# A change to a kernel

A Trainium2 kernel in raw Bass. Each change is traced through the code before it is run; then its result is given, and at the end why.

## The inputs

The reference program's inputs, by name, type and shape:

~~~text
x: float32 [1250, 768]
src: int32 [20000]
dst: int32 [20000]
edge_weight1: float32 [20000, 1]
L0_gnn_W_ah: float32 [768, 768]
L0_gnn_b_ah: float32 [768]
L0_gnn_W0: float32 [768, 768]
L0_gnn_a_src0: float32 [4, 192]
L0_gnn_a_dst0: float32 [4, 192]
L0_gnn_b0: float32 [768]
L0_gnn_W1: float32 [768, 768]
L0_gnn_a_src1: float32 [4, 192]
L0_gnn_a_dst1: float32 [4, 192]
L0_gnn_b1: float32 [768]
L0_gnn_W2: float32 [768, 768]
L0_gnn_a_src2: float32 [4, 192]
L0_gnn_a_dst2: float32 [4, 192]
L0_gnn_b2: float32 [768]
L0_gnn_W_out: float32 [2304, 768]
L0_gnn_b_out: float32 [768]
L0_mix_W_qkv: float32 [2304, 768]
L0_mix_W_proj: float32 [768, 768]
L0_mix_b_proj: float32 [768]
L0_ffn_Wd: float32 [64, 768]
L0_ffn_Wg: float32 [4, 64]
L0_ffn_We: float32 [4, 64, 64]
L0_ffn_be: float32 [4, 64]
L0_ffn_Wu: float32 [768, 64]
L0_ffn_gamma: float32 [768]
~~~

## The kernel

This version passes the check below. Parts that the changes do not touch are left out, as marked.

~~~python
from contextlib import ExitStack
import concourse.bass as bass
from concourse import mybir
F32 = mybir.dt.float32
F32R = mybir.dt.float32r
BF16 = mybir.dt.bfloat16
FP16 = mybir.dt.float16
I16 = mybir.dt.int16
I32 = mybir.dt.int32
U8 = mybir.dt.uint8
ALU = mybir.AluOpType
ACT = mybir.ActivationFunctionType
AX = mybir.AxisListType
N = 1250
P = 125
NT = N // P
D = 768
KT = D // 128
LAYERS = 3
HL = 4
C = D // HL
HEADS = LAYERS * HL
PAIRS = HEADS // 2
PC = 2 * C
PK = PC // 128
E = 20000
ET = E // P
CE = 4
CHUNKS = ET // CE
R = 64
EX = 4
CLS = 5
EPS = 1e-5
SLOPE = 0.2
def whole(n):
    return -(-n // 32) * 32
ROW = 4 * N
X1_AT = whole(2 * NT * N)
MASK_AT = whole(X1_AT + KT * ROW)
XN_AT = whole(MASK_AT + NT * N)
XL_AT = whole(XN_AT + KT * ROW)
STAGE_AT = whole(XL_AT + KT * ROW)
ACC_AT = MASK_AT + 4 * 3008
ARENA = 201600
CH = [(0, 418), (418, 416), (834, 416)]
DH = 64
class Counter:
    def __init__(self, engine, sem):
        self.engine, self.sem, self.n = engine, sem, 0
    def done(self, instruction):
        self.n += 1
        instruction.then_inc(self.sem, 1)
        self.engine.wait_ge(self.sem, self.n)
def split_matmul(nc, psum, stationary, moving, first, last):
    (s_high, s_low), (m_high, m_low) = stationary, moving
    nc.tensor.matmul(psum, s_high, m_high, start=first, stop=False)
    nc.tensor.matmul(psum, s_high, m_low, start=False, stop=False)
    return nc.tensor.matmul(psum, s_low, m_high, start=False, stop=last)
def build(nc, x, src_t, dst_t, dst_c, w_ah, b_ah, w_gat, a_gat, w_pair, b_gat, w_out, b_out,
          w_qkv, w_proj, b_proj, w_down, w_route, b_exp, w_up, gamma, out):
    def scratch(name, shape):
        return nc.dram_tensor("scratch_" + name, shape, F32, kind="Internal").ap()
    dram_ends = scratch("ends", (CHUNKS, 2))
    dram_a, dram_low = scratch("a", (HEADS, N)), scratch("low", (HEADS, 1))
    dram_uv = scratch("uv", (2 * HEADS, N))
    dram_y = scratch("y", (PAIRS, 128, N))
    dram_res = scratch("res", (NT, P, D))
    ctx = ExitStack()
    with ctx:
        def sb(name, shape, dt=F32):
            return ctx.enter_context(nc.sbuf_tensor(name, shape, dt))
        base = -(-nc.sbuf_base // 32) * 32
        sb("arena", [128, ARENA // 4])
        def at(name, offset, shape, dt=F32):
            return nc.alloc_sbuf_tensor_at(name, shape, dt, offset=base + offset)
        cnt = at("cnt", 0, [P, NT, N], I16)
        x1T = at("x1T", X1_AT, [128, KT, N])
        mask = at("mask", MASK_AT, [P, NT, N], U8)
        xnh = at("xnh", XN_AT, [128, KT, N], F32R)
        xnl = at("xnl", XL_AT, [128, KT, N], F32R)
        acc = at("acc", ACC_AT, [P, NT, D])
        ident = sb("ident", [128, 128])
        identb = sb("identb", [128, 128], BF16)
        ones = sb("ones", [128, DH])
        ab = sb("ab", [P, NT, 2 * HEADS])
        acol = sb("acol", [P, HEADS, NT])
        ncol = sb("ncol", [P, HEADS, NT])
        bah = sb("bah", [128, KT])
        uv = sb("uv", [P, NT, 2 * HEADS])
        reach_row = sb("reach_row", [1, NT * 2], I32)
        psum = ctx.enter_context(nc.psum_tensor("psum", [128, 8 * 512], F32))
        def bank(b):
            return psum[:, 512 * b:512 * (b + 1)]
        front(nc, locals())
        attention(nc, locals())
        projection(nc, locals())
        convolutions(nc, locals())
        adapter(nc, locals())
def front(nc, g):
    at, x1T, cnt, mask, xnh, xnl, ab, acol, ncol = (g[k] for k in "at x1T cnt mask xnh xnl ab acol ncol".split())
    ident, identb, ones, bank, psum = (g[k] for k in "ident identb ones bank psum".split())
    with ExitStack() as ctx:
        def sb(name, shape, dt=F32):
            return ctx.enter_context(nc.sbuf_tensor(name, shape, dt))
# ... lines 105 to 113 stand in the diff
        node_i = at("node_i", STAGE_AT + 12064, [P, N], I32)
        node_id = at("node_id", STAGE_AT + 17088, [P, N], FP16)
        some = [at(f"some{i}", STAGE_AT + 19616 + 2528 * i, [P, N], BF16) for i in range(2)]
        aT = at("aT", STAGE_AT + 24672, [HEADS, N])
        WS = STAGE_AT + 30720
        w_raw = [at(f"wah_raw{i}", WS + 3072 * i, [128, KT, 128]) for i in range(2)]
        w_high = [at(f"wah_high{i}", WS + 3072 * (2 + i), [128, KT, 128], F32R) for i in range(2)]
        w_low = [at(f"wah_low{i}", WS + 3072 * (4 + i), [128, KT, 128], F32R) for i in range(2)]
        chunk_i = at("chunk_i", MASK_AT, [CHUNKS, CE * P], I32)
        chunk_f = at("chunk_f", MASK_AT + 2048, [CHUNKS, CE * P])
        wa = sb("wa", [128, KT, 2 * HEADS])
        spare = sb("spare", [1, 1])
        low = sb("low_a", [HEADS, 1])
        src_i, dst_i = sb("src_i", [P, ET], I32), sb("dst_i", [P, ET], I32)
        src_f, dst_f = sb("src_f", [P, ET]), sb("dst_f", [P, ET])
        ends = sb("ends", [CHUNKS, 2])
        ends_bc = sb("ends_bc", [NT, CHUNKS, 2])
        start_i, start = sb("start_i", [NT, 1], I32), sb("start", [NT, 2])
        chunk_no_i, chunk_no = sb("chunk_no_i", [NT, CHUNKS], I32), sb("chunk_no", [NT, CHUNKS])
        in_reach = sb("in_reach", [NT, CHUNKS])
        reach_f, reach = sb("reach_f", [NT, 2]), sb("reach", [NT, 2], I32)
        stats = sb("stats", [P, 2, 2, 6])
        moments = sb("moments", [P, NT, 2])
# ... lines 137 to 146 stand in the diff
        eps_ready, ends_ready, ends_in = sem("eps_ready"), sem("ends_ready"), sem("ends_in")
        node_ready, var_ready, std_ready = sem("node_ready"), sem("var_ready"), sem("std_ready")
# ... lines 149 to 160 stand in the diff
            sp.wait_ge(ends_ready, 1)
# ... lines 162 to 177 stand in the diff
            sp.wait_ge(scores_out, 32)
            sp.wait_ge(bias_in, 16)
        @block.gpsimd
        def _(pool):
            own = Counter(pool, pool_own)
            nc.gpsimd.iota(start_i[:, :], pattern=[[0, 1]], base=0, channel_multiplier=P).then_inc(const_ready, 1)
            nc.gpsimd.iota(chunk_no_i[:, :], pattern=[[1, CHUNKS]], base=0, channel_multiplier=0).then_inc(const_ready, 1)
            own.done(nc.gpsimd.memset(ident[:, :], 0.0))
            nc.gpsimd.affine_select(out=ident[:, :], in_=ident[:, :], compare_op=ALU.not_equal, fill=1.0,
                                    base=0, pattern=[[-1, 128]], channel_multiplier=1).then_inc(const_ready, 1)
            pool.wait_ge(const_ready, 3)
            nc.gpsimd.tensor_copy(identb[:, :], ident[:, :]).then_inc(const_ready, 1)
            nc.gpsimd.memset(ones[:, :], 1.0).then_inc(const_ready, 1)
            for o in range(KT):
                pool.wait_ge(high_ready, o + 1)
                if o >= 2:
# ... lines 194 to 200 stand in the diff
        def _(dve):
            own = Counter(dve, dve_own)
            nc.vector.memset(eps[:, :], EPS).then_inc(eps_ready, 1)
            def statistics(t):
                dve.wait_ge(x_in[t], 16)
                nc.vector.bn_stats(stats[:, t % 2, 0, :], xN[:, t, 0:D // 2]).then_inc(dve_own, 1)
                own.n += 1
                own.done(nc.vector.bn_stats(stats[:, t % 2, 1, :], xN[:, t, D // 2:D]))
                nc.vector.bn_aggr(moments[:, t, :], stats[:, t % 2, :, :]).then_inc(var_ready, 1)
            def low_part(i):
                t, half = i // 2, i % 2
                dve.wait_ge(xt_free, i + 1)
                part = (slice(None), slice(3 * half, 3 * half + 3), slice(t * P, (t + 1) * P))
                nc.vector.tensor_tensor(xnl[part], bank(i % 4)[:, 0:3 * P].rearrange("p (k n) -> p k n", k=3),
                                        xnh[part].bitcast(F32), ALU.subtract).then_inc(xl_ready, 1)
            statistics(0)
            for t in range(NT):
                if t + 1 < NT:
                    statistics(t + 1)
                if t >= 1:
                    low_part(2 * t - 2)
                    low_part(2 * t - 1)
                dve.wait_ge(std_ready, t + 1)
                own.done(nc.vector.reciprocal(rstd[:, t:t + 1], std[:, t:t + 1]))
                nc.vector.tensor_scalar(xN[:, t, :], xN[:, t, :], moments[:, t, 0:1], rstd[:, t:t + 1],
                                        ALU.subtract, ALU.mult).then_inc(xn_ready, 1)
                if t == 2:
                    dve.wait_ge(edges_in, 48)
                    own.done(nc.vector.tensor_copy(chunk_f[:, :], chunk_i[:, :]))
                    own.done(nc.vector.tensor_copy(src_f[:, :], src_i[:, :]))
                    own.done(nc.vector.tensor_copy(dst_f[:, :], dst_i[:, :]))
                    own.done(nc.vector.tensor_reduce(ends[:, 0:1], chunk_f[:, :], axis=AX.X, op=ALU.min))
                    nc.vector.tensor_reduce(ends[:, 1:2], chunk_f[:, :], axis=AX.X, op=ALU.max).then_inc(ends_ready, 1)
            low_part(2 * NT - 2)
            low_part(2 * NT - 1)
            dve.wait_ge(const_ready, 2)
            own.done(nc.vector.tensor_copy(start[:, 0:1], start_i[:, :]))
            own.done(nc.vector.tensor_scalar(start[:, 1:2], start[:, 0:1], float(P), None, ALU.add))
            own.done(nc.vector.tensor_copy(chunk_no[:, :], chunk_no_i[:, :]))
            dve.wait_ge(ends_in, 32)
            own.done(nc.vector.tensor_scalar(in_reach[:, :], ends_bc[:, :, 0], start[:, 1:2], None, ALU.is_lt))
            own.done(nc.vector.scalar_tensor_tensor(in_reach[:, :], ends_bc[:, :, 1], start[:, 0:1], in_reach[:, :],
                                                    op0=ALU.is_ge, op1=ALU.mult))
            far = float(2 * CHUNKS)
            own.done(nc.vector.tensor_scalar(in_reach[:, :], in_reach[:, :], -1.0, -far, ALU.add, ALU.mult))
            own.done(nc.vector.tensor_tensor(ends_bc[:, :, 0], chunk_no[:, :], in_reach[:, :], ALU.add))
            own.done(nc.vector.tensor_tensor(ends_bc[:, :, 1], chunk_no[:, :], in_reach[:, :], ALU.subtract))
            own.done(nc.vector.tensor_reduce(reach_f[:, 0:1], ends_bc[:, :, 0], axis=AX.X, op=ALU.min))
            own.done(nc.vector.tensor_reduce(reach_f[:, 1:2], ends_bc[:, :, 1], axis=AX.X, op=ALU.max))
            own.done(nc.vector.tensor_scalar(reach_f[:, 0:1], reach_f[:, 0:1], float(CHUNKS - 1), None, ALU.min))
# ... lines 251 to 271 stand in the diff
            dve.wait_ge(reach_in, 16)
            units = dve.alloc_register("dve_units")
            dve.reg_mov(units, 0)
            with dve.Fori(0, NT) as it:
                first = dve.value_load(g["reach_row"][0:1, bass.ds(2 * it, 1)], min_val=0, max_val=CHUNKS - 1)
                final = dve.value_load(g["reach_row"][0:1, bass.ds(2 * it + 1, 1)], min_val=1, max_val=CHUNKS)
                with dve.Fori(first, final) as c:
                    for e in range(CE):
                        dve.reg_add(units, units, 1)
                        dve.wait_ge(hot_free, dve.snap(units))
                        nc.vector.tensor_scalar(hot_dst[:, e, 0:P], node_id[:, bass.ds(it * P, P)],
                                                dst_f[:, bass.ds(c * CE + e, 1)], None, ALU.is_equal)\
                            .then_inc(hot_ready, 1)
                        nc.vector.tensor_scalar(hot_src[:, e, :], node_id[:, :], src_f[:, bass.ds(c * CE + e, 1)],
                                                None, ALU.is_equal).then_inc(hot_ready, 1)
            for j in range(NT):
                dve.wait_ge(cnt_free, 1 + 4 * NT)
# ... lines 289 to 294 stand in the diff
            own.done(nc.vector.tensor_scalar(ncol[:, :, :], acol[:, :, :], SLOPE - 1.0, None, ALU.mult))
        @block.scalar
        def _(act):
            def deviation(t):
                act.wait_ge(var_ready, t + 1)
                nc.scalar.activation(std[:, t:t + 1], moments[:, t, 1:2], ACT.Sqrt, bias=eps[:, :]).then_inc(std_ready, 1)
            act.wait_ge(eps_ready, 1)
            deviation(0)
            for i in range(2 * NT):
                t, half = i // 2, i % 2
                if half == 0 and t + 1 < NT:
                    deviation(t + 1)
                act.wait_ge(xt_full, i + 1)
                nc.scalar.activation(xnh[:, 3 * half:3 * half + 3, t * P:(t + 1) * P],
                                     bank(i % 4)[:, 0:3 * P].rearrange("p (k n) -> p k n", k=3), ACT.Copy)\
                    .then_inc(xt_free, 1)
            def high_part(o):
                act.wait_ge(raw_in[o % 2], 16 * (o // 2 + 1))
                if o >= 2:
                    act.wait_ge(x1_full, 3 * (o - 1))
                nc.scalar.activation(w_high[o % 2][:, :, :], w_raw[o % 2][:, :, :], ACT.Copy).then_inc(high_ready, 1)
            high_part(0)
            high_part(1)
            act.wait_ge(bias_in, 16)
            for i in range(KT * 3):
                o, (c0, n) = i // 3, CH[i % 3]
                if i % 3 == 0 and 1 <= o < KT - 1:
                    high_part(o + 1)
                act.wait_ge(x1_full, i + 1)
                nc.scalar.activation(x1T[:, o, c0:c0 + n], bank(4 + i % 3)[:, 0:n], ACT.Relu,
                                     bias=g["bah"][:, o:o + 1]).then_inc(x1_free, 1)
# ... lines 326 to 332 stand in the diff
            act.sem_inc(cnt_free, 1)
            with act.Fori(0, NT) as it:
                act.wait_ge(cnt_full, it + 1)
                nc.scalar.activation(spare[:, :], eps[0:1, :], ACT.Copy).then_inc(cnt_free, 1)
                for b, tiles in enumerate((4, 4, 2)):
                    nc.scalar.activation(cnt[:, 4 * b:4 * b + tiles, bass.ds(it * P, P)],
                                         bank(b)[0:P, 0:128 * tiles].rearrange("p (j n) -> p j n", n=128)[:, :, 0:P],
                                         ACT.Copy).then_inc(cnt_free, 1)
            for i in range(2 * NT):
                j, half = i // 2, i % 2
                act.wait_ge(some_full, i + 1)
                nc.scalar.activation(mask[:, 5 * half:5 * half + 5, j * P:(j + 1) * P],
                                     bank(3 + i % 4)[0:P, :].bitcast(BF16)[:, 0:640].rearrange("p (t n) -> p t n", n=128)[:, :, 0:P],
                                     ACT.Copy).then_inc(some_free, 1)
        @block.tensor
        def _(pe):
            pe.wait_ge(const_ready, 5)
            for i in range(2 * NT):
                t, half = i // 2, i % 2
                if not half:
                    pe.wait_ge(xn_ready, t + 1)
                if i >= 4:
                    pe.wait_ge(xl_ready, i - 3)
                for k in range(3):
                    f = 3 * half + k
                    last = nc.tensor.transpose(bank(i % 4)[:, k * P:(k + 1) * P], xN[:, t, f * 128:(f + 1) * 128],
                                               ident[0:P, 0:P])
                last.then_inc(xt_full, 1)
            pe.wait_ge(xl_ready, 2 * NT)
            for i in range(KT * 3):
                o, (c0, n) = i // 3, CH[i % 3]
                if i % 3 == 0:
                    pe.wait_ge(low_ready, o + 1)
                if i >= 3:
                    pe.wait_ge(x1_free, i - 2)
                for k in range(KT):
                    last = split_matmul(nc, bank(4 + i % 3)[:, 0:n], (w_high[o % 2][:, k, :], w_low[o % 2][:, k, :]),
# ... lines 370 to 376 stand in the diff
                                            x1T[:, k, t * P:(t + 1) * P], wa[:, k, :], start=k == 0, stop=k == KT - 1)
            last.then_inc(ab_full, 1)
            for i, (c0, n) in enumerate(CH):
                for k in range(KT):
                    last = nc.tensor.matmul(bank(4 + i)[0:HEADS, 0:n], wa[:, k, 0:HEADS], x1T[:, k, c0:c0 + n],
                                            start=k == 0, stop=k == KT - 1)
                last.then_inc(at_full, 1)
            pe.wait_ge(node_ready, 2)
            pe.wait_ge(reach_in, 16)
            units = pe.alloc_register("pe_units")
            pe.reg_mov(units, 0)
            with pe.Fori(0, NT) as it:
                pe.wait_ge(cnt_free, 4 * it + 1)
                for b, n in enumerate((512, 512, 256)):
                    nc.tensor.matmul(bank(b)[0:P, 0:n], zero[:, 0:P], zero[:, 0:n], start=True,
                                     stop=False, skip_group_check=True)
                first = pe.value_load(g["reach_row"][0:1, bass.ds(2 * it, 1)], min_val=0, max_val=CHUNKS - 1)
                final = pe.value_load(g["reach_row"][0:1, bass.ds(2 * it + 1, 1)], min_val=1, max_val=CHUNKS)
                with pe.Fori(first, final) as c:
                    for e in range(CE):
                        pe.reg_add(units, units, 2)
                        pe.wait_ge(hot_ready, pe.snap(units))
                        for j in range(NT):
                            last = nc.tensor.matmul(psum[0:P, 128 * j:128 * j + P], hot_src[:, e, j * P:(j + 1) * P],
                                                    hot_dst[:, e, 0:P], start=False, stop=False, skip_group_check=True)
                        last.then_inc(hot_free, 1)
                nc.tensor.matmul(psum[0:P, bass.ds(it * 128, P)], identb[0:P, 0:P], identb[0:P, 0:P], start=False,
                                 stop=True, skip_group_check=True).then_inc(cnt_full, 1)
            for i in range(2 * NT):
                j, half = i // 2, i % 2
                if not half:
                    pe.wait_ge(some_ready, j + 1)
                if i >= 4:
                    pe.wait_ge(some_free, i - 3)
                if i < 4:
                    pe.wait_ge(at_ready, len(CH))
                for k in range(5):
                    t = 5 * half + k
                    last = nc.tensor.transpose(bank(3 + i % 4)[0:P, :].bitcast(BF16)[:, 128 * k:128 * k + P],
                                               some[j % 2][:, t * P:(t + 1) * P], identb[0:P, 0:P])
                last.then_inc(some_full, 1)
def attention(nc, g):
    at, xnh, xnl, mask, ab, uv, ident, ones, bank = (g[k] for k in "at xnh xnl mask ab uv ident ones bank".split())
    with ExitStack() as ctx:
        def sb(name, shape, dt=F32):
            return ctx.enter_context(nc.sbuf_tensor(name, shape, dt))
        def sem(name):
            return ctx.enter_context(nc.semaphore(name))
        S = STAGE_AT
        w_raw = at("wq_raw", S, [128, KT, 384])
        w_high = at("wq_high", S + 9216, [128, KT, 384], F32R)
        w_low = at("wq_low", S + 18432, [128, KT, 384], F32R)
        kf = at("kf", S + 27648, [P, NT, 128])
        vf = at("vf", S + 32768, [P, NT, 129])
        qf = at("qf", S + 37952, [128, N])
        ke = at("ke", S + 42976, [P, 2, 2, 128])
        qe = [at(f"qe{i}", S + 45024 + 1696 * i, [128, 418]) for i in range(2)]
        den = at("den", S + 48416, [128, 418])
        y = at("y", S + 50112, [128, N])
        junk = at("junk", S + 55136, [P, N], BF16)
        arow = [at(f"arow{i}", S + 57664 + 5024 * i, [P, N]) for i in range(2)]
        uvT = at("uvT", S + 57664, [2 * HEADS, N])
        kvb, ksb = sb("kvb", [128, 128]), sb("ksb", [128, 128])
        ksum = sb("ksum", [128, 1])
        amax = sb("amax", [P, HEADS, NT])
        head_amax = sb("head_amax", [P, 2, NT])
        spare = sb("spare2", [1, 1])
        low = sb("low", [P, HEADS])
        m = sb("m", [P, NT, HEADS])
        arow_in = [sem(f"arow_in{i}") for i in range(2)]
        (raw_in, low_in, kv_high, kv_low, q_high, q_low_w, kv_full, k_exp, k_ready, q_full,
         q_exp, q_ready, acc_full, kvb_ready, num_full, y_ready, y_out, head_max, uv_ready, uvt_full, uvt_ready,
         uv_out, dve_own, zeroed, ones_col) = (sem(s) for s in (
             "raw_in low_in kv_high kv_low q_high q_low_w kv_full k_exp k_ready q_full "
             "q_exp q_ready acc_full kvb_ready num_full y_ready y_out head_max uv_ready uvt_full uvt_ready uv_out "
             "attn_own zeroed ones_col").split())
        block = ctx.enter_context(nc.Block())
        KG = NT // 2
        ND = [(6, 7), (5, 2), (6, 7)]
        @block.sync
        def _(sp):
            sp.dma_start(low[:, :], g["dram_low"].rearrange("h a -> (h a)").partition_broadcast(P)).then_inc(low_in, 16)
# ... lines 459 to 471 left out
        def _(pool):
# ... lines 473 to 475 left out
            def low_parts(part, high, low_sem, n):
                pool.wait_ge(high, n)
                nc.gpsimd.tensor_tensor(w_low[:, :, part], w_raw[:, :, part], w_high[:, :, part].bitcast(F32),
                                        ALU.subtract).then_inc(low_sem, 1)
# ... lines 480 to 489 left out
        def _(dve):
# ... lines 491 to 494 left out
            with dve.Fori(0, PAIRS) as i:
# ... lines 496 to 519 left out
                def q_features(c):
                    c0, n = CH[c]
# ... lines 522 to 527 left out
                for c, (c0, n) in enumerate(CH):
# ... lines 529 to 540 left out
                for c, (c0, n) in enumerate(CH):
# ... lines 542 to 551 left out
            own.done(nc.vector.tensor_tensor(uv[:, :, 0:HEADS], mx, low[:, :].unsqueeze(1).to_broadcast([P, NT, HEADS]), ALU.add))
# ... lines 553 to 555 left out
            own.done(nc.vector.tensor_tensor(uv[:, :, 0:HEADS], b_, m[:, :, :], ALU.subtract))
            nc.vector.scalar_tensor_tensor(uv[:, :, HEADS:2 * HEADS], b_, SLOPE, m[:, :, :],
                                           op0=ALU.mult, op1=ALU.subtract).then_inc(uv_ready, 1)
        @block.scalar
        def _(act):
# ... lines 561 to 567 left out
            with act.Fori(0, PAIRS) as i:
# ... lines 569 to 576 left out
                for c, (c0, n) in enumerate(CH):
# ... lines 578 to 588 left out
        def _(pe):
# ... lines 590 to 592 left out
            with pe.Fori(0, PAIRS) as i:
# ... lines 594 to 607 left out
                for c, (c0, n) in enumerate(CH):
# ... lines 609 to 619 left out
                for c, (c0, n) in enumerate(CH):
# ... lines 621 to 629 left out
            for b, (t0, n) in enumerate(((0, 4), (4, 4), (8, 2))):
                for t in range(n):
                    last = nc.tensor.transpose(bank(b)[0:2 * HEADS, 128 * t:128 * t + P], uv[:, t0 + t, :], ident[0:P, 0:P])
                last.then_inc(uvt_full, 1)
def projection(nc, g):
    at, bank = g["at"], g["bank"]
    with ExitStack() as ctx:
        def sem(name):
            return ctx.enter_context(nc.semaphore(name))
        yh = at("yh", XN_AT, [128, KT, N], F32R)
        yl = at("yl", XL_AT, [128, KT, N], F32R)
        wh = at("wproj_high", STAGE_AT, [128, KT, D], F32R)
        wl = at("wproj_low", STAGE_AT + 18432, [128, KT, D], F32R)
        S = STAGE_AT + 36864
        w_raw = [at(f"wproj_raw{i}", S + 3072 * i, [128, D]) for i in range(2)]
        y_raw = [at(f"y_raw{i}", S + 6144 + 5024 * i, [128, N]) for i in range(2)]
        xt = [at(f"xt{i}", S + 16192 + 3072 * i, [P, D]) for i in range(3)]
        bp = at("bp", S + 25408, [P, D])
        y_in = [sem(f"y_in{i}") for i in range(2)]
        w_in = [sem(f"wproj_in{i}") for i in range(2)]
        x_in = [sem(f"xt_in{i}") for i in range(3)]
        res_out = [sem(f"res_out{i}") for i in range(3)]
        bp_in, wh_ready, wl_ready, yh_ready, yl_ready, xb_ready, p_full, p_free = (
            sem(s) for s in "bp_in wph_ready wpl_ready yh_ready yl_ready xb_ready p_full p_free".split())
        block = ctx.enter_context(nc.Block())
        @block.sync
        def _(sp):
# ... lines 657 to 662 left out
            sp.dma_start(bp[:, :], g["b_proj"].partition_broadcast(P)).then_inc(bp_in, 16)
# ... lines 664 to 674 left out
        def _(pool):
            for k in range(KT):
                pool.wait_ge(wh_ready, k + 1)
                nc.gpsimd.tensor_tensor(wl[:, k, :], w_raw[k % 2][:, :], wh[:, k, :].bitcast(F32), ALU.subtract)\
# ... lines 679 to 691 left out
        def _(dve):
            for k in range(KT):
                dve.wait_ge(yh_ready, k + 1)
                nc.vector.tensor_tensor(yl[:, k, :], y_raw[k % 2][:, :], yh[:, k, :].bitcast(F32), ALU.subtract)\
                    .then_inc(yl_ready, 1)
            for t in range(NT):
                dve.wait_ge(xb_ready, t + 1)
                for half in range(2):
                    i, c = 2 * t + half, slice(384 * half, 384 * (half + 1))
# ... lines 701 to 704 left out
        def _(pe):
            for k in range(KT):
                pe.wait_ge(yl_ready, k + 1)
                pe.wait_ge(wl_ready, k + 1)
                for i in range(8):
                    t, c = i // 2, slice(384 * (i % 2), 384 * (i % 2 + 1))
                    nodes = slice(t * P, (t + 1) * P)
                    last = split_matmul(nc, bank(i)[0:P, 0:384], (yh[:, k, nodes], yl[:, k, nodes]),
                                        (wh[:, k, c], wl[:, k, c]), k == 0, k == KT - 1)
                    if k == KT - 1:
                        last.then_inc(p_full, 1)
            for i in range(8, 2 * NT):
# ... lines 717 to 719 left out
                for k in range(KT):
                    last = split_matmul(nc, bank(i % 8)[0:P, 0:384], (yh[:, k, nodes], yl[:, k, nodes]),
                                        (wh[:, k, c], wl[:, k, c]), k == 0, k == KT - 1)
                last.then_inc(p_full, 1)
def convolutions(nc, g):
    at, acc, x1T, cnt, acol, ncol, ident, bank = (g[k] for k in "at acc x1T cnt acol ncol ident bank".split())
    with ExitStack() as ctx:
        def sb(name, shape, dt=F32):
            return ctx.enter_context(nc.sbuf_tensor(name, shape, dt))
        def sem(name):
            return ctx.enter_context(nc.semaphore(name))
        RING = 4
        LEAD = 2
        x1h = [at(f"x1h{i}", MASK_AT + 3008 * i, [128, KT, P], F32R) for i in range(2)]
        x1l = [at(f"x1l{i}", MASK_AT + 3008 * (2 + i), [128, KT, P], F32R) for i in range(2)]
        S = ACC_AT + 4 * NT * D
# ... lines 736 to 745 left out
        woh, wol = (at(n, S + 85280 + 9216 * i, [128, PK, D], F32R) for i, n in enumerate(("woh", "wol")))
        a_pair, b_pair = sb("a_pair", [P, 2, NT]), sb("b_pair", [P, PC])
        total = sb("total", [P, 5, 2])
        (raw_in, row_in, bias_in, bias_used, acc_in, ones_col, wh_ready, wl_ready, xh_ready, xl_ready, h_full, h_ready,
         pair_ready, z_ready, e_ready, prob_ready, prob_free, sum_full, g_ready, t_full, t_high, t_ready, o_full, o_free,
         total_own) = (sem(s) for s in (
             "raw_in row_in bias_in bias_used acc_in h_ones wh_ready wl_ready xh_ready xl_ready h_full h_ready pair_ready "
             "z_ready e_ready prob_ready prob_free sum_full g_ready t_full t_high t_ready o_full o_free total_own").split())
# ... lines 754 to 760 left out
        def _(sp):
            for t in range(NT):
                sp.dma_start(acc[:, t, :], g["b_out"].partition_broadcast(P)).then_inc(acc_in, 16)
            sp.dma_start(wp_raw, g["w_pair"][PAIRS - 1]).then_inc(raw_in, 16)
            with sp.Fori(0, PAIRS) as i:
                sp.wait_ge(z_ready, 1 + TILES * i)
                for s in range(2):
# ... lines 768 to 772 left out
                    if not s:
# ... lines 774 to 777 left out
                        sp.dma_start(b_pair[:, :], g["b_gat"][bass.ds(i, 1), :].to_broadcast([P, PC])).then_inc(bias_in, 16)
# ... lines 779 to 783 left out
        def _(pool):
            nc.gpsimd.memset(hN[:, :, 0:1], 1.0).then_inc(ones_col, 1)
            nc.gpsimd.memset(hN[:, :, PC + 1:PC + 2], 1.0).then_inc(ones_col, 1)
            def low_part(low, raw, high, n):
                pool.wait_ge(wh_ready, n)
                nc.gpsimd.tensor_tensor(low[:, :, :], raw, high[:, :, :].bitcast(F32), ALU.subtract).then_inc(wl_ready, 1)
# ... lines 790 to 794 left out
        def _(dve):
            dve.sem_inc(prob_free, 3)
            dve.wait_ge(acc_in, 16 * NT)
            with dve.Fori(0, PAIRS) as i:
# ... lines 799 to 819 left out
                def normalise(s):
                    if s == 0:
                        dve.wait_ge(bias_in, 16 * (i + 1))
                    for b in range(5):
                        dve.wait_ge(sum_full, 1 + 10 * i + 5 * s + b + 1)
                        both = bank(b)[0:P, 0:386].rearrange("p (t c) -> p t c", t=2)
                        own(nc.vector.tensor_scalar(total[:, b, :], both[:, :, C * s], 1e-16, None, ALU.add))
                        own(nc.vector.reciprocal(total[:, b, :], total[:, b, :]))
                        for t in range(2):
                            nc.vector.scalar_tensor_tensor(gN[:, 2 * b + t, C * s:C * (s + 1)], both[:, t, 1 - s:C + 1 - s], total[:, b, t:t + 1],
                                                           b_pair[:, C * s:C * (s + 1)], op0=ALU.mult, op1=ALU.add)\
                                .then_inc(g_ready, 1)
                for t in range(NT):
                    dve.wait_ge(xh_ready, NT * i + t + 1)
                    nc.vector.tensor_tensor(x1l[t % 2][:, :, 0:P], x1T[:, :, t * P:(t + 1) * P],
                                            x1h[t % 2][:, :, 0:P].bitcast(F32), ALU.subtract).then_inc(xl_ready, 1)
# ... lines 836 to 844 left out
                def low_part(gr):
                    for part, (ks, b) in enumerate(((slice(0, 2), TB[gr % 2][0]), (slice(2, 3), TB[gr % 2][1]))):
                        n = ks.stop - ks.start
                        dve.wait_ge(t_high, 2 * (GR * i + gr) + part + 1)
                        nc.vector.scalar_tensor_tensor(
                            xll[gr % 2][:, ks, :], bank(b)[:, 0:n * 2 * P].rearrange("p (k n) -> p k n", k=n), 0.0,
                            xlh[gr % 2][:, ks, :].bitcast(F32), op0=ALU.max, op1=ALU.subtract).then_inc(t_ready, 1)
                low_part(0)
                for gr in range(GR):
                    if gr + 1 < GR:
                        low_part(gr + 1)
                    for o in range(4 * gr, 4 * gr + 4):
                        t, half = o // 2, o % 2
                        dve.wait_ge(o_full, 1 + OT * i + o + 1)
                        here = acc[:, t, 384 * half:384 * (half + 1)]
# ... lines 860 to 904 left out
        def _(pe):
# ... lines 906 to 908 left out
            with pe.Fori(0, PAIRS) as i:
                pe.wait_ge(wl_ready, 2 * i + 1)
                pe.wait_ge(t_ready, 1 + 2 * GR * i)
                for t in range(NT):
                    pe.wait_ge(xl_ready, NT * i + t + 1)
# ... lines 914 to 937 left out
                def transposes(gr):
# ... lines 939 to 941 left out
                    for k in range(PK):
                        b, c0 = (TB[gr % 2][0], 250 * k) if k < 2 else (TB[gr % 2][1], 0)
                        for t in range(2):
                            last = nc.tensor.transpose(bank(b)[:, c0 + t * P:c0 + (t + 1) * P],
                                                       gN[:, 2 * gr + t, 128 * k:128 * (k + 1)], ident[0:P, 0:P])
# ... lines 947 to 966 left out
def adapter(nc, g):
    at, acc, ident, bank = (g[k] for k in "at acc ident bank".split())
    with ExitStack() as ctx:
        def sb(name, shape, dt=F32):
            return ctx.enter_context(nc.sbuf_tensor(name, shape, dt))
        def sem(name):
            return ctx.enter_context(nc.semaphore(name))
        W = EX + EX * R
        S = ACC_AT + 4 * NT * D
        xn2T = at("xn2T", X1_AT, [128, KT, N])
        xn = [at(f"xn2_{i}", S + 3072 * i, [P, D])[:, :] for i in range(3)]
        res = [at(f"res{i}", S + 9216 + 3072 * i, [P, D])[:, :] for i in range(4)]
        wd = at("wd", S + 21504, [128, KT, R])[:, :, :]
        wr = at("wr", S + 23040, [R, W])[:, :]
        wu = at("wu", S + 24128, [R, D])[:, :]
        gam = at("gam", S + 27200, [R, D])[:, :]
# ... lines 983 to 992 left out
        res_in = [sem(f"res_in{i}") for i in range(4)]
        eps_ready = sem("eps2_ready")
        x2_ready, var_ready, std_ready = sem("x2_ready"), sem("var2_ready"), sem("std2_ready")
        (w_in, own_s, xn_ready, xt_full, xt_free, d_full, f_ready, r_full, r_free, el_ready, ex_ready, wu_ready,
         comb_ready, c_full, full_ready, up_full, y_ready, out_done) = (sem(s) for s in (
             "aw_in own2 xn2_ready xt2_full xt2_free d_full f_ready r_full r_free el_ready ex_ready wu_ready comb_ready "
             "c_full full_ready up_full ay_ready out_done").split())
        block = ctx.enter_context(nc.Block())
        @block.sync
        def _(sp):
            for t in range(NT):
# ... lines 1004 to 1006 left out
                if t == 3:
# ... lines 1008 to 1010 left out
                    sp.dma_start(gam, g["gamma"].partition_broadcast(R)).then_inc(w_in, 16)
                    sp.dma_start(be, g["b_exp"].partition_broadcast(P)).then_inc(w_in, 16)
# ... lines 1013 to 1017 left out
        def _(dve):
            own = Counter(dve, own_s)
            nc.vector.memset(eps[:, :], EPS).then_inc(eps_ready, 1)
            def statistics(t):
# ... lines 1022 to 1025 left out
                nc.vector.bn_stats(stats[:, t % 2, 0, :], acc[:, t, 0:D // 2]).then_inc(own_s, 1)
                own.n += 1
                own.done(nc.vector.bn_stats(stats[:, t % 2, 1, :], acc[:, t, D // 2:D]))
                nc.vector.bn_aggr(moments[:, t, :], stats[:, t % 2, :, :]).then_inc(var_ready, 1)
            statistics(0)
            for t in range(NT):
# ... lines 1032 to 1035 left out
                if t >= 3:
                    dve.wait_ge(xt_full, 2 * (t - 2))
                nc.vector.tensor_scalar(xn[t % 3], acc[:, t, :], moments[:, t, 0:1], rstd[:, t:t + 1],
                                        ALU.subtract, ALU.mult).then_inc(xn_ready, 1)
# ... lines 1040 to 1043 left out
            own.done(nc.vector.tensor_reduce(best[:, :], logit, axis=AX.X, op=ALU.max))
            best_b = best[:, :].unsqueeze(2).to_broadcast([P, NT, EX])
            nc.vector.tensor_tensor(el[:, :, :], logit, best_b, ALU.subtract).then_inc(el_ready, 1)
# ... lines 1047 to 1053 left out
            own.done(nc.vector.tensor_reduce(total[:, :], el[:, :, :], axis=AX.X, op=ALU.add))
# ... lines 1055 to 1066 left out
            for t in range(NT):
                for half in range(2):
                    i = 2 * t + half
                    dve.wait_ge(up_full, i + 1)
                    here = acc[:, t, 384 * half:384 * (half + 1)]
                    nc.vector.tensor_tensor(here, here, bank(3 + i % 5)[0:P, 0:384], ALU.add).then_inc(y_ready, 1)
        @block.scalar
        def _(act):
# ... lines 1075 to 1079 left out
            for i in range(2 * NT):
                t, half = i // 2, i % 2
                if half == 0 and t + 1 < NT:
                    deviation(t + 1)
                act.wait_ge(xt_full, i + 1)
                nc.scalar.activation(xn2T[:, 3 * half:3 * half + 3, t * P:(t + 1) * P],
                                     bank(i % 4)[:, 0:3 * P].rearrange("p (k n) -> p k n", k=3), ACT.Copy).then_inc(xt_free, 1)
            for i, (c0, n) in enumerate(CH):
# ... lines 1088 to 1095 left out
        def _(pe):
            for i in range(2 * NT):
                t, half = i // 2, i % 2
                if not half:
# ... lines 1100 to 1102 left out
                for k in range(3):
                    f = 3 * half + k
                    last = nc.tensor.transpose(bank(i % 4)[:, k * P:(k + 1) * P], xn[t % 3][:, f * 128:(f + 1) * 128], ident[0:P, 0:P])
                last.then_inc(xt_full, 1)
            pe.wait_ge(xt_free, 2 * NT)
            pe.wait_ge(w_in, 80)
            for i, (c0, n) in enumerate(CH):
# ... lines 1110 to 1112 left out
            pe.wait_ge(f_ready, len(CH))
# ... lines 1114 to 1118 left out
            for b, (t0, n) in enumerate(((0, 4), (4, 4), (8, 2))):
                for t in range(n):
                    last = nc.tensor.transpose(bank(b)[0:R, t * P:(t + 1) * P], comb[:, t0 + t, :], ident[0:P, 0:P])
                last.then_inc(c_full, 1)
            pe.wait_ge(wu_ready, 1)
            for t in range(NT):
                if t in (0, 4, 8):
                    pe.wait_ge(full_ready, t // 4 + 1)
                for half in range(2):
                    i = 2 * t + half
                    if i >= 5:
                        pe.wait_ge(y_ready, i - 4)
                    nc.tensor.matmul(bank(3 + i % 5)[0:P, 0:384], fT[:, t * P:(t + 1) * P], wu[:, 384 * half:384 * (half + 1)],
                                     start=True, stop=True).then_inc(up_full, 1)
def kernel(**inputs):
# ... lines 1134 to 1139 left out
    gat = [a[f"L0_gnn_W{i}"] for i in range(LAYERS)]
    qkv = a["L0_mix_W_qkv"].T.reshape(KT, 128, 3, PAIRS, 128).transpose(3, 1, 0, 2, 4).reshape(PAIRS, 128, KT, 384)
    data = {
# ... lines 1143 to 1148 left out
        "w_gat": np.stack([tiles(w) for w in gat]),
        "a_gat": np.stack([np.stack([a[f"L0_gnn_a_src{i}"].reshape(D), a[f"L0_gnn_a_dst{i}"].reshape(D)]) for i in range(LAYERS)]),
        "w_pair": np.stack(([tiles(w[:, c:c + PC]) for w in gat for c in (0, PC)] * 2)[1:PAIRS + 1]),
        "b_gat": np.stack([a[f"L0_gnn_b{i}"] for i in range(LAYERS)]).reshape(PAIRS, PC),
        "w_out": a["L0_gnn_W_out"].reshape(PAIRS, PK, 128, D).transpose(0, 2, 1, 3),
# ... lines 1154 to 1158 left out
        "w_route": np.concatenate([a["L0_ffn_Wg"].T, a["L0_ffn_We"].reshape(EX * R, R).T], axis=1),
# ... lines 1160 to 1168 left out
    args.append(nc.dram_tensor("out_0", (N, D), F32, kind="ExternalOutput").ap())
# ... lines 1170 to 1172 left out
~~~

## The check

Each version is built for the chip and then run in the instruction-level simulator with its race detector on. The run must end, and the outputs must be finite and agree with the reference within bounds. A version can fail by a data race, a semaphore race, a deadlock, NaN or inf, wrong values, a read of memory that it has not written, or a refusal by the build. The simulator fills memory that was never written with NaN and refuses most reads of bytes that still belong to an earlier tile.

## Change 1, to the kernel above

~~~diff
--- before.py
+++ after.py
@@ -105,9 +105,9 @@
         def sem(name):
             return ctx.enter_context(nc.semaphore(name))
         xN = at("xN", STAGE_AT, [P, NT, D])
-        wl = at("wl", STAGE_AT, [128, KT, D])
-        a_bc = at("a_bc", STAGE_AT + 4 * KT * D, [128, 2, D])
-        prod = at("prod", STAGE_AT + 4 * (KT + 2) * D, [128, C])
+        wl = [at(f"wl{i}", 2 * KT * D * i, [128, KT // 2, D]) for i in range(2)]
+        a_bc = at("a_bc", 4 * KT * D, [128, 2, D])
+        prod = at("prod", MASK_AT + 4096, [128, C])
         hot_src = at("hot_src", STAGE_AT, [P, CE, N], BF16)
         hot_dst = at("hot_dst", STAGE_AT + 10016, [P, CE, 128], BF16)
         zero = at("zero", STAGE_AT + 11040, [P, 512], BF16)
@@ -137,10 +137,11 @@
         rstd, std, eps = sb("rstd", [P, NT]), sb("std", [P, NT]), sb("eps", [P, 1])
         x_in = [sem(f"x_in{t}") for t in range(NT)]
         raw_in = [sem(f"raw_in{i}") for i in range(2)]
-        edges_in, high_ready, low_ready, xl_ready, a_low, bias_in, wl_in, reach_in = (sem(s) for s in "edges_in high_ready low_ready xl_ready a_low bias_in wl_in reach_in".split())
+        wl_in = [sem(f"wl_in{i}") for i in range(2)]
+        edges_in, high_ready, low_ready, xl_ready, a_low, bias_in, reach_in = (sem(s) for s in "edges_in high_ready low_ready xl_ready a_low bias_in reach_in".split())
         const_ready, wl_used, reach_ready, scores_out = (sem(s) for s in "const_ready wl_used reach_ready scores_out".split())
         xn_ready, xt_full, xt_free, x1_full, x1_free = (sem(s) for s in "xn_ready xt_full xt_free x1_full x1_free".split())
-        wa_ready, ab_full, at_full, at_ready = (sem(s) for s in "wa_ready ab_full at_full at_ready".split())
+        ab_full, at_full, at_ready = (sem(s) for s in "ab_full at_full at_ready".split())
         hot_ready, hot_free, cnt_full, cnt_free = (sem(s) for s in "hot_ready hot_free cnt_full cnt_free".split())
         some_ready, some_full, some_free, dve_own, pool_own = (
             sem(s) for s in "some_ready some_full some_free dve_own pool_own".split())
@@ -149,12 +150,24 @@
         block = ctx.enter_context(nc.Block())
         @block.sync
         def _(sp):
+            def half_layer(i):
+                layer, half = i // 2, i % 2
+                if i >= 2:
+                    sp.wait_ge(wl_used, i - 1)
+                sp.dma_start(wl[half][:, :, :], g["w_gat"][layer, :, half * KT // 2:(half + 1) * KT // 2, :])\
+                    .then_inc(wl_in[half], 16)
+                if not half:
+                    if layer:
+                        sp.wait_ge(wl_used, i)
+                    sp.dma_start(a_bc[:, :, :], g["a_gat"][layer].partition_broadcast(128)).then_inc(wl_in[0], 16)
             for t in range(NT):
                 sp.dma_start(xN[:, t, :], g["x"][t * P:(t + 1) * P, :]).then_inc(x_in[t], 16)
                 if t == 1:
                     sp.dma_start(chunk_i[:, :], g["dst_c"]).then_inc(edges_in, 16)
                     sp.dma_start(src_i[:, :], g["src_t"]).then_inc(edges_in, 16)
                     sp.dma_start(dst_i[:, :], g["dst_t"]).then_inc(edges_in, 16)
+            half_layer(0)
+            half_layer(1)
             for o in range(2):
                 sp.dma_start(w_raw[o][:, :, :], g["w_ah"][o]).then_inc(raw_in[o], 16)
             sp.dma_start(g["bah"][:, :], g["b_ah"]).then_inc(bias_in, 16)
@@ -162,16 +175,10 @@
             sp.dma_start(g["dram_ends"], ends[:, :]).then_inc(ends_in, 16)
             sp.wait_ge(ends_in, 16)
             sp.dma_start(ends_bc[:, :, :], g["dram_ends"].partition_broadcast(NT)).then_inc(ends_in, 16)
-            for layer in range(LAYERS):
-                if layer == 0:
-                    sp.wait_ge(xt_full, 2 * NT)
-                if layer == 1:
-                    sp.wait_ge(reach_ready, 1)
-                    sp.dma_start(g["reach_row"][0:1, :], reach[:, :]).then_inc(reach_in, 16)
-                if layer:
-                    sp.wait_ge(wl_used, layer)
-                sp.dma_start(wl[:, :, :], g["w_gat"][layer]).then_inc(wl_in, 16)
-                sp.dma_start(a_bc[:, :, :], g["a_gat"][layer].partition_broadcast(128)).then_inc(wl_in, 16)
+            for i in range(2, 2 * LAYERS):
+                half_layer(i)
+            sp.wait_ge(reach_ready, 1)
+            sp.dma_start(g["reach_row"][0:1, :], reach[:, :]).then_inc(reach_in, 16)
             sp.wait_ge(a_low, 2)
             sp.dma_start(g["dram_a"], aT[:, :]).then_inc(scores_out, 16)
             sp.dma_start(g["dram_low"], low[:, :]).then_inc(scores_out, 16)
@@ -194,7 +201,7 @@
                     pool.wait_ge(x1_full, 3 * (o - 1))
                 nc.gpsimd.tensor_tensor(w_low[o % 2][:, :, :], w_raw[o % 2][:, :, :], w_high[o % 2][:, :, :].bitcast(F32),
                                         ALU.subtract).then_inc(low_ready, 1)
-            pool.wait_ge(wl_used, LAYERS)
+            pool.wait_ge(xt_full, 2 * NT)
             nc.gpsimd.iota(node_i[:, :], pattern=[[1, N]], base=0, channel_multiplier=0).then_inc(node_ready, 1)
             nc.gpsimd.memset(zero[:, :], 0.0).then_inc(node_ready, 1)
         @block.vector
@@ -251,21 +258,22 @@
             own.done(nc.vector.tensor_scalar(reach_f[:, 1:2], reach_f[:, 1:2], 0.0, 1.0, ALU.max, ALU.add))
             nc.vector.tensor_copy(reach[:, :], reach_f[:, :]).then_inc(reach_ready, 1)
             for layer in range(LAYERS):
-                dve.wait_ge(wl_in, 32 * (layer + 1))
                 for k in range(KT):
+                    half = k * 2 // KT
+                    if k % (KT // 2) == 0:
+                        dve.wait_ge(wl_in[half], (16 if half else 32) * (layer + 1))
                     for s in range(2):
                         for h in range(HL):
                             col = s * HEADS + layer * HL + h
                             last = nc.vector.tensor_tensor_reduce(
-                                out=prod[:, :], in0=wl[:, k, h * C:(h + 1) * C], in1=a_bc[:, s, h * C:(h + 1) * C],
+                                out=prod[:, :], in0=wl[half][:, k % (KT // 2), h * C:(h + 1) * C],
+                                in1=a_bc[:, s, h * C:(h + 1) * C],
                                 scale=1.0, scalar=0.0, op0=ALU.mult, op1=ALU.add, accum_out=wa[:, k, col:col + 1])
-                            own.done(last)
-                nc.vector.tensor_copy(prod[:, 0:1], ident[:, 0:1]).then_inc(wl_used, 1)
-            dve.wait_ge(wl_used, LAYERS)
-            nc.vector.tensor_copy(prod[:, 1:2], ident[:, 0:1]).then_inc(wa_ready, 1)
-            dve.wait_ge(at_ready, len(CH))
-            own.done(nc.vector.tensor_reduce(low[:, :], aT[:, :], axis=AX.X, op=ALU.min))
-            nc.vector.tensor_scalar(aT[:, :], aT[:, :], low[:, :], None, ALU.subtract).then_inc(a_low, 2)
+                            if (k + 1) % (KT // 2) == 0 and s and h == HL - 1:
+                                last.then_inc(wl_used, 1)
+                                dve.wait_ge(wl_used, 2 * layer + half + 1)
+                            else:
+                                own.done(last)
             dve.wait_ge(node_ready, 1)
             own.done(nc.vector.tensor_copy(node_id[:, :], node_i[:, :]))
             dve.sem_inc(hot_free, CE)
@@ -289,6 +297,9 @@
                 if j >= 2:
                     dve.wait_ge(some_full, 2 * (j - 1))
                 nc.vector.tensor_scalar(some[j % 2][:, :], cnt[:, j, :], 1.0, None, ALU.min).then_inc(some_ready, 1)
+            dve.wait_ge(at_ready, len(CH))
+            own.done(nc.vector.tensor_reduce(low[:, :], aT[:, :], axis=AX.X, op=ALU.min))
+            nc.vector.tensor_scalar(aT[:, :], aT[:, :], low[:, :], None, ALU.subtract).then_inc(a_low, 2)
             dve.wait_ge(ab_full, 1)
             own.done(nc.vector.tensor_copy(ab[:, :, :], bank(7)[0:P, 0:NT * 2 * HEADS].rearrange("p (t h) -> p t h", t=NT)))
             own.done(nc.vector.tensor_copy(acol[:, :, :], ab[:, :, 0:HEADS].rearrange("p t h -> p h t")))
@@ -326,7 +337,6 @@
                 if i % 3 == 0 and o + 2 < KT:
                     act.wait_ge(low_ready, o + 1)
                     act.dma_start(w_raw[o % 2][:, :, :], g["w_ah"][o + 2]).then_inc(raw_in[o % 2], 16)
-            act.wait_ge(wl_used, LAYERS)
             for i, (c0, n) in enumerate(CH):
                 act.wait_ge(at_full, i + 1)
                 nc.scalar.activation(aT[:, c0:c0 + n], bank(4 + i)[0:HEADS, 0:n], ACT.Copy).then_inc(at_ready, 1)
@@ -370,7 +380,7 @@
                                         (xnh[:, k, c0:c0 + n], xnl[:, k, c0:c0 + n]), k == 0, k == KT - 1)
                 last.then_inc(x1_full, 1)
             pe.wait_ge(x1_free, KT * 3)
-            pe.wait_ge(wa_ready, 1)
+            pe.wait_ge(wl_used, 2 * LAYERS)
             for t in range(NT):
                 for k in range(KT):
                     last = nc.tensor.matmul(bank(7)[0:P, t * 2 * HEADS:(t + 1) * 2 * HEADS],
~~~

### Trace

1. The hunks in order.
- Buffers: `wl` becomes two half tiles [128, 3, 768] at arena bytes 0 and 9216. `a_bc` moves to 18432, `prod` to `MASK_AT + 4096`.
- Semaphores: `wl_in` becomes a list of two, and `wa_ready` goes.
- SP: adds `half_layer(i)`, calls 0 and 1 early and 2..5 after `ends_bc`. The `xt_full` wait goes, and the `reach_row` DMA comes after all weight loads.
- Pool: waits `xt_full` 20 instead of `wl_used` 3 before `node_i` and `zero`.
- DVE: the score-weight loop waits per half, and the last op of a half increments `wl_used`. The `aT`/`low` work moves behind the `some` loop.
- ACT: the `wl_used` wait before the `aT` copies goes.
- PE: waits `wl_used` 6 instead of `wa_ready` 1.

2. Addresses. `cnt` is 2·10·1250 = 25000 bytes, so `X1_AT` = 25024. Each half is 3·768·4 = 9216 bytes: 0..9216 and 9216..18432. `a_bc` is 6144 bytes, 18432..24576, below 25024, so `x1T` is untouched. `MASK_AT` = 55040; `chunk_f` covers offsets 2048..4048 there, `prod` 4096..4864, and `mask` ends at 12500. `prod` therefore meets only `mask`, and the weights meet only `cnt`.

3. Loads by hand. `half * KT // 2` gives 0 and 3, `(half+1) * KT // 2` gives 3 and 6, matching the three-row tile.
- i=0: wl[0] and a_bc each add 16 to `wl_in[0]`, making 32. i=1: `wl_in[1]` is 16.
- i=2: waits `wl_used` 1, loads wl[0], then waits `wl_used` 2 before a_bc. `wl_in[0]` reaches 64.
- i=3: waits 2. i=4: waits 3, then 4 for a_bc. i=5: waits 4. The finals are 96 and 48.

DVE waits `(16 if half else 32) * (layer + 1)`: 32, 16, 64, 32, 96, 48. These agree.

4. Can a later DMA help meet an earlier wait? The Trainium skill warns that two DMAs in flight on one semaphore can fill each other's count. Within `wl_in[0]` a layer's two DMAs are both required by the 32, so the full total means both landed. Layer 1's first DMA needs `wl_used` 1, which DVE gives only after passing `wl_in[0]` 32. For i=3, `wl_used` 2 comes after `wl_in[1]` 16. No overlap of generations exists.

5. Is a half overwritten while read? `half = k * 2 // KT` is 0 for k=0,1,2 and 1 for k=3,4,5. At k=2, s=1, h=3 `last.then_inc(wl_used, 1)` fires and DVE waits 1; at k=5 it waits 2. In layer 2 the waits are 5 and 6. Every other op goes through `own.done`, so all of a half's reads are complete when its count appears. The a_bc reload waits for `wl_used` 2·layer, both halves of the previous layer. The successive writes of `prod` are likewise each waited for. The index `k % (KT // 2)` selects rows 0..2.

6. Is `wa` complete for PE? `pe.wait_ge(wl_used, 2 * LAYERS)` is met only by the sixth half. All earlier `wa` writes were waited for by DVE before that instruction issued. The loss of `wa_ready` is covered.

7. `cnt` is written by ACT over the weight bytes. ACT waits `cnt_full`; PE produces that after passing `wl_used` 6, independent of how many chunk trips the loop makes. Weight DMAs were seen landed by DVE before its reads. The chain DMA, DVE, PE, ACT orders both the DMA writes and the DVE reads before the `cnt` write. `mask` over `prod` comes still later, behind `some_full`. The first two loads have no wait, but no printed front instruction touches 0..24576 before them.

8. The STAGE bytes. `xN` covers 0..30720 there. Pool writes `zero` at 11040..12064 and `node_i` at 12064..17064. Does `xt_full` 20 prove `xN` free? PE's 20 increments sit on the last transpose of each group, and the skill states that matmuls complete in program order. Each tile's group followed `xn_ready`, which DVE sets on its last access of that tile; the `bn_stats` reads were waited for earlier. The x DMAs were waited for through `x_in`. So `xN` is dead.

9. DVE then writes `node_id` (17088..19588), `hot_src` (0..10000), `hot_dst` and `some`, all on former `xN`. `dve.wait_ge(node_ready, 1)` still precedes them, and Pool passed `xt_full` 20 before that increment. PE's read of `zero` retains `node_ready` 2.

10. `aT`, at 24672..29672, used to lie over `prod`, which is why ACT waited on `wl_used`. With `prod` in the mask area, only `xN` underlies it, and `at_full` follows all transposes on PE. Neighbours: `some[1]` ends at 24644 and `w_raw` begins at 30720. Delayed DVE reads of `aT` are thus not overwritten by the hot or some buffers.

11. Moved `aT` work. It waits `at_ready` 3 after the `some` loop. SP waits `a_low` 2 before its two output DMAs and then `scores_out` 32. PE's small transposes wait `at_ready`, which ACT gives, not DVE's `a_low`. Nothing printed earlier needs `a_low`.

12. Cycle search.
- SP reaches `ends_ready` after loads that need no wait; DVE gives it at t == 2, needing only x tiles, PE and ACT. `ends_in` 32 lets DVE through to `reach_ready`, then the halves.
- SP at i=2 waits `wl_used` 1, and DVE's first two halves are already loaded. SP at i=5 waits 4, while DVE can finish four halves from i=0..3 plus the layer-1 a_bc. Good.
- SP sends `reach_row` after i=5; DVE reads it only after `wl_used` 6 and `node_ready`, and needs nothing from SP in between.
- Pool needs `high_ready` and `x1_full`, produced by ACT and PE; those need `xl_ready` 20, which DVE gives before this stage.
- PE waits `wl_used` 6, then gives `at_full`; ACT copies and gives the first `cnt_free`. The hot loop then runs with `hot_free` seeded to 4. No cycle closes.

13. Legality. The new operands are fp32 SBUF tiles starting at partition 0, so both tensor inputs of the reduce share a quadrant. The semaphore count is unchanged: one more for `wl_in`, one fewer for `wa_ready`. The removed copies from `ident` only served as signals. The names `wl0` and `wl1` clash with no printed tensor; the omitted lines cannot be checked for this.

14. Weighing. No fault has been followed to a failure. The riskiest new access is the weight staging in `cnt`'s bytes; it is closed by `pe.wait_ge(wl_used, 2 * LAYERS)` ahead of everything leading to `cnt_full`. Next is Pool's earlier write over `xN`, closed by `pool.wait_ge(xt_full, 2 * NT)`. The forecast is that the version passes.

Verdict before the run: it passes the check (chance of passing: 92 in 100).

### Result

The version passed the check.

## Why change 1 passed

A near version failed with a data race:

~~~text
RaceCondition: Single-core race (core 0)
WRITE(prod_59) without proper synchronization with prior op WRITE(prod_59) which is DVE instruction #138, but this WRITE is only synchronized with DVE instructions through #137.
Prior Instruction I-371 : DVE TensorCopy wait:S[dve_own]>=70 out=[dt.float32@prod_59_set:[[192, 128], [1, 1]]] in=[dt.float32@ident_set:[[128, 128], [1, 1]]]  update:S[wl_used]++1
[cut]
~~~

From that version to this one:

~~~diff
--- before.py
+++ after.py
@@ -142,5 +142,5 @@
         const_ready, wl_used, reach_ready, scores_out = (sem(s) for s in "const_ready wl_used reach_ready scores_out".split())
         xn_ready, xt_full, xt_free, x1_full, x1_free = (sem(s) for s in "xn_ready xt_full xt_free x1_full x1_free".split())
-        wa_ready, ab_full, at_full, at_ready = (sem(s) for s in "wa_ready ab_full at_full at_ready".split())
+        ab_full, at_full, at_ready = (sem(s) for s in "ab_full at_full at_ready".split())
         hot_ready, hot_free, cnt_full, cnt_free = (sem(s) for s in "hot_ready hot_free cnt_full cnt_free".split())
         some_ready, some_full, some_free, dve_own, pool_own = (
@@ -270,9 +270,9 @@
                                 in1=a_bc[:, s, h * C:(h + 1) * C],
                                 scale=1.0, scalar=0.0, op0=ALU.mult, op1=ALU.add, accum_out=wa[:, k, col:col + 1])
-                            own.done(last)
-                    if k % (KT // 2) == KT // 2 - 1:
-                        nc.vector.tensor_copy(prod[:, 0:1], ident[:, 0:1]).then_inc(wl_used, 1)
-            dve.wait_ge(wl_used, 2 * LAYERS)
-            nc.vector.tensor_copy(prod[:, 1:2], ident[:, 0:1]).then_inc(wa_ready, 1)
+                            if (k + 1) % (KT // 2) == 0 and s and h == HL - 1:
+                                last.then_inc(wl_used, 1)
+                                dve.wait_ge(wl_used, 2 * layer + half + 1)
+                            else:
+                                own.done(last)
             dve.wait_ge(node_ready, 1)
             own.done(nc.vector.tensor_copy(node_id[:, :], node_i[:, :]))
@@ -381,5 +381,5 @@
                 last.then_inc(x1_full, 1)
             pe.wait_ge(x1_free, KT * 3)
-            pe.wait_ge(wa_ready, 1)
+            pe.wait_ge(wl_used, 2 * LAYERS)
             for t in range(NT):
                 for k in range(KT):
~~~

The riskiest spot is the boundary between the two halves of a layer, where one DVE write of `prod` follows another. In the near version `nc.vector.tensor_copy(prod[:, 0:1], ident[:, 0:1])` incremented `wl_used` and DVE did not wait for it. The next reduce waited only on `wl_in[1]`, whose layer 0 load has no `wl_used` wait.

I-371 waits for `dve_own` 70. The code gives 20 for statistics, 10 for reciprocals, 4 at `t == 2`, 12 for the reach and 24 reduces: 70. So I-371 is the copy after layer 0's first half. The later write is not printed; likely it is the first reduce at k = 3.

Here the last reduce itself carries `last.then_inc(wl_used, 1)`, and `dve.wait_ge(wl_used, 2 * layer + half + 1)` follows at once; every other reduce goes through `own.done`. No write of `prod` is left open.

The rule, that DVE program order does not order two writes of the same bytes, comes from the message. The Trainium skill's VectorE page backs a semaphore for same-engine read-after-write, not for this pair of writes.

The original kernel had the same unwaited copy. There the next layer's `wl_in` DMA was issued only after `sp.wait_ge(wl_used, layer)`, so `dve.wait_ge(wl_in, 32 * (layer + 1))` covered it, and `dve.wait_ge(wl_used, LAYERS)` covered the last.

On a chip. No chip run of this version is shown, and a pass in the simulator leaves that open.

The trace in hindsight. Step 5 decided it: "The successive writes of `prod` are likewise each waited for", which is what the near version lacked.

Step 2 is false in "`prod` therefore meets only `mask`": `x1h[1]` covers 3008 to 6008 from `MASK_AT` and also holds 4096 to 4864. It belongs to the later convolutions block.

Step 12 is false in "those need `xl_ready` 20": `x1_full` does, but the first two `high_ready` increments come from `high_part(0)` and `high_part(1)`, which wait only for `raw_in` and follow the `xt_full` loop. It is also false in "needing only x tiles, PE and ACT": before `ends_ready` DVE waits `edges_in` 48, from SP's loads at `t == 1`, and PE's transposes wait `const_ready` 5 from Pool. Neither waits on anything later, so the conclusion of no cycle stands.

Step 13 left name clashes to omitted lines; the build's success shows that it refused no name. The run also supports steps 7, 8 and 12 on reuse and deadlock in the simulator.

To carry over. When one load per layer is split into several already issued loads, check whether an unwaited signalling instruction on the same engine was ordered only through the old load's wait, and whether its scratch output is written again.
